# A change to a kernel

A Trainium2 kernel in raw Bass. Each change is traced through the code before it is run; then its result is given, and at the end why.

## The inputs

From the reference program:

~~~python
kernel_name = 'mk_seq_postln_d2_jaxref_r4_2a3e0e'
~~~

The reference program's inputs, by name, type and shape:

~~~text
L0_attn_x: float32 [8, 512, 256]
L0_attn_Wq: float32 [256, 256]
L0_attn_Wk: float32 [256, 256]
L0_attn_Wv: float32 [256, 256]
L0_attn_Wo: float32 [256, 256]
L0_ffn_w_red: float32 [256, 16]
L0_ffn_wg: float32 [8, 16]
L0_ffn_W1: float32 [8, 256, 512]
L0_ffn_b1: float32 [8, 512]
L0_ffn_W2: float32 [8, 512, 256]
L0_ffn_b2: float32 [8, 256]
L1_attn_qkv_w: float32 [256, 768]
L1_attn_qkv_b: float32 [768]
L1_attn_rq_w: float32 [256, 64]
L1_attn_rq_b: float32 [64]
L1_attn_rkv_w: float32 [256, 128]
L1_attn_rkv_b: float32 [128]
L1_attn_rout_w: float32 [64, 256]
L1_attn_rout_b: float32 [256]
L1_attn_out_w: float32 [256, 256]
L1_attn_out_b: float32 [256]
L1_attn_gl_w: float32 [16, 1]
L1_attn_gr_w: float32 [16, 1]
L1_ffn_ln_g: float32 [256]
L1_ffn_ln_b: float32 [256]
L1_ffn_bn_g: float32 [256]
L1_ffn_bn_b: float32 [256]
L1_ffn_bn_mean: float32 [256]
L1_ffn_bn_var: float32 [256]
L1_ffn_Wr: float32 [256, 8]
L1_ffn_br: float32 [8]
L1_ffn_W_down: float32 [8, 256, 64]
L1_ffn_b_down: float32 [8, 64]
L1_ffn_W_up: float32 [8, 64, 256]
L1_ffn_b_up: float32 [8, 256]
~~~

## The kernel

This version passes the check below. Parts that the changes do not touch are left out, as marked.

~~~python
import concourse.bass as bass
from concourse import mybir
from contextlib import ExitStack
f32 = mybir.dt.float32
bf16 = mybir.dt.bfloat16
i32 = mybir.dt.int32
u32 = mybir.dt.uint32
ALU = mybir.AluOpType
ACT = mybir.ActivationFunctionType
AX = mybir.AxisListType
P = 128
B, S, D = 8, 512, 256
H, HD = 16, 16
NT = S // P
KC = D // P
# ... lines 16 to 21 left out
LAT, CH = 64, S // 64
LH = 4
LD = LH * HD
NEG = -1e30
# ... lines 26 to 32 left out
NG = H // GH
VW = 32
# ... lines 35 to 50 left out
    def step(self, ins):
        ins.then_inc(self.sem, 1)
        self.n += 1
    def settle(self):
        self.eng.wait_ge(self.sem, self.n)
def spread(ap, n, count):
    return ap.rearrange("p (r c) -> p r c", r=1).to_broadcast([P, count, n])
CONST = {"id": P, "mS0": P, "mT0": P, "tri": P, "less": E}
# ... lines 59 to 67 left out
        self.at, n, free = {}, [0] * count, list(range(count))
        for kind, b, i, j in seq:
# ... lines 70 to 77 left out
class Causal:
    AT = {0: 0, 3: 512, 1: 640, 2: 1024}
# ... lines 80 to 83 left out
def schedule0():
    plan, out = Causal, []
    def at(time, kind, b, i=0, j=0):
        out.append((time, len(out), kind, b, i, j))
    for b in range(B):
        g0 = NG * b
# ... lines 90 to 137 left out
def layer0_attention(nc, m, g, a, w, xs_dram, park):
# ... lines 139 to 151 left out
    with ExitStack() as ctx:
        def sb(name, shape, dt=f32):
            return ctx.enter_context(nc.sbuf_tensor(f"first_{name}", shape, dt))
        QS, KS = [sb(f"q_stack{i}", [P, H, S], bf16) for i in range(2)], [sb(f"k_stack{i}", [P, H, S], bf16) for i in range(2)]
        PT = m["arena"][:, :].rearrange("p (s w) -> p s w", s=plan.SLOTS)
        V = [sb(f"values{i}", [P, NT, H, VW]) for i in range(2)]
        xT = [sb(f"xT{i}", [P, KC, S]) for i in range(2)]
        halves, parts = sb("halves", [P, 2, 2, S]), sb("parts", [P, 2, 3, S], bf16)
        OT, A, AT = sb("OT", [P, NG, S]), sb("attended", [P, NT, D]), sb("attendedT", [P, KC, S])
        nm, MB, MS = sb("maxima", [P, NG, NT, GH]), sb("m_parts", [P, NG, NT, 3 * GH], bf16), sb("m_turned", [3 * GH, 2, S], bf16)
        zero = sb("zero", [P, XW])
        rec, st, mv = sb("recips", [P, NT, H]), sb("stats", [P, NT, 6]), sb("mean_var", [P, NT, 2])
        ve, rstd = sb("var_eps", [P, NT]), sb("rstd", [P, NT])
        x_all = g["x_all"]
        lp = Loop(nc, ctx, ["xt0", "xt1", "v_set", "k_set", "zero_set", "cleared", "qk_ps", "summed", "hi", "rest", "mid", "lo",
                            "park0", "park1", "stack0", "stack1", "v_ps", "s_ps", "s_max", "split", "m_ps", "m_dma0", "m_dma1",
                            "m_dma2", "m_dma3", "c_ps", "exps", "pv_ps", "o_in", "o_ps", "a_ps", "y_ps", "var", "rstd",
                            "x_new", "xn_ps", "lg_ps", "read0", "read1", "dve_chain"] + [f"x{b}" for b in range(B)])
# ... lines 170 to 175 left out
        def is_read(eng, use):
            bank, before = work[use]
            eng.wait_ge(read[bank], before + 1)
        with nc.Block(no_gpsimd_drain=True) as block:
# ... lines 180 to 220 left out
            def _(pe):
                def claim(use):
                    bank, before = work[use]
                    if before:
                        pe.wait_ge(read[bank], before)
                    return wk[bank]
                for kind, b, i, j in seq:
                    q, k = QS[b % 2], KS[b % 2]
                    if kind == "qk":
# ... lines 230 to 232 left out
                        lo = j * 2 * D + i * P
# ... lines 234 to 265 left out
                    elif kind == "exp":
# ... lines 267 to 274 left out
                        lo = 0
# ... lines 276 to 288 left out
                    elif kind == "values":
# ... lines 290 to 299 left out
                        for kt in (2 * j, 2 * j + 1):
                            lo = plan.AT[kt]
# ... lines 302 to 342 left out
            def _(act):
                for kind, b, i, j in seq:
# ... lines 345 to 367 left out
                    elif kind == "exp":
                        n = (NG * b + i) * NEXP + j
                        heads, tiles = plan.EXP[j]
                        each, lo = sum(S - kt * P for kt in tiles), plan.AT[tiles[0]]
# ... lines 372 to 385 left out
                        name, sem = ("turn_a", "a_ps") if kind == "a_in" else ("turn_x", "xn_ps")
# ... lines 387 to 436 left out
                                dve.tensor_copy(part, nm[:, i, :, :]).then_inc(lp["split"], 1)
# ... lines 438 to 463 left out
                        dve.tensor_scalar(ve[:, :], mv[:, :, 1], EPS, None, ALU.add).then_inc(lp["var"], 1)
# ... lines 465 to 495 left out
                        pool.tensor_tensor(rstd[:, :], ve[:, :], m["half"][:, 0:NT], ALU.pow).then_inc(lp["rstd"], 1)
        lp.clear()
def route(nc, m, g, a, w, late, xs_dram):
    with ExitStack() as ctx:
        def sb(name, shape, dt=f32):
            return ctx.enter_context(nc.sbuf_tensor(name, shape, dt))
# ... lines 502 to 509 left out
        which = sb("which", [P, TILES])
# ... lines 511 to 519 left out
        sems = Loop(nc, ctx, ["dve_chain", "low", "exp", "hot", "ranked", "placed"])
        scattered = ctx.enter_context(nc.semaphore("scattered"))
        ps = m["ps"]
        with nc.Block() as block:
# ... lines 524 to 537 left out
            def _(pe):
                pe.wait_ge(sems["hot"], 1)
                flat = oneb[:, :, :].rearrange("p t e -> p (t e)")
# ... lines 541 to 544 left out
                ch = Chain(dve, sems["dve_chain"])
                def step(ins):
                    ch.step(ins)
                    ch.settle()
# ... lines 549 to 615 left out
def experts(nc, m, g, w, xs_dram, ys_dram):
    NX, NY = 12, 4
    with ExitStack() as ctx:
        def sb(name, shape, dt=f32):
            return ctx.enter_context(nc.sbuf_tensor(f"expert_{name}", shape, dt))
# ... lines 621 to 625 left out
        ve, rstd = sb("var_eps", [P, NY]), sb("rstd", [P, NY])
        lp = Loop(nc, ctx, [f"x_in{i}" for i in range(NX)] + [f"y_out{i}" for i in range(NY)]
                  + ["x_ps", "x_turned", "h_ps", "near", "h_sum", "h_act", "y_ps", "y_read", "var", "rstd", "y_new", "dve_chain"])
        ps, pair = m["ps"], m["pair"]
        with nc.Block(no_gpsimd_drain=True) as block:
# ... lines 631 to 644 left out
            def _(pe):
# ... lines 646 to 653 left out
                def up(j):
# ... lines 655 to 707 left out
                    pool.tensor_tensor(rstd[:, k:k + 1], ve[:, k:k + 1], m["half"][:, 0:1], ALU.pow).then_inc(lp["rstd"], 1)
            @block.vector
            def _(dve):
                ch = Chain(dve, lp["dve_chain"])
                dve.wait_ge(w["loaded"], 16 * (KC + FC + 2))
                for s in range(MT + 2):
# ... lines 714 to 728 left out
                    if 1 <= s < MT + 1:
# ... lines 730 to 745 left out
                        dve.tensor_scalar(ve[:, k:k + 1], mv[:, k, 1:2], EPS, None, ALU.add).then_inc(lp["var"], 1)
        lp.clear()
class Local:
    AT = {0: 0, 1: 256, 2: 512, 3: 768}
# ... lines 750 to 752 left out
def schedule1():
    plan, out = Local, []
    def at(time, kind, b, i=0, j=0):
        out.append((time, len(out), kind, b, i, j))
    for b in range(B):
        g0 = NG * b
        at(g0 - 8.02, "gather", b)
        for c in range(KC):
            at(g0 - 7.6 + 0.1 * c, "turn_x", b, c)
# ... lines 762 to 768 stand in the diff
            t = g0 - 7 + i
            at(t + 0.02, "qk", b, i)
            for n, kind in enumerate(("hi", "rest", "mid", "lo", "park")):
                at(t + 0.09 + 0.09 * n, kind, b, i)
        at(g0 - 3.5, "stack", b)
        at(g0 - 0.95, "rq", b)
        at(g0 - 0.85, "rq_in", b)
# ... lines 776 to 788 stand in the diff
        at(g0 + 0.3, "l_sum", b)
        at(g0 + 0.45, "l_p", b)
        for g in range(NG):
            t = g0 + g
# ... lines 793 to 796 left out
            at(t - 0.68, "turned", b, g)
            at(t - 0.68 + 0.03, "send", b, g)
            for u in range(len(plan.EXP)):
                at(t + (u + 0.2) / len(plan.EXP), "exp", b, g, u)
            for j in range(2):
# ... lines 802 to 831 stand in the diff
        at(t + 2.94, "r_exp", b)
        at(t + 3.0, "choose", b)
        at(t + 3.1, "near", b)
        at(t + 3.2, "h", b)
        at(t + 3.3, "h_in", b)
        at(t + 3.97, "store", b)
    return [item[2:] for item in sorted(out)]
def layer1(nc, m, g, ys_dram, park, out_dram):
    plan, seq = Local, schedule1()
# ... lines 841 to 847 stand in the diff
        return [(readers[kind], b, i)] if kind in readers else []
    work = Banks(seq, takes, frees, 3)
    w, at = {}, 0
# ... lines 851 to 853 left out
    for k in ("qkv", "out", "rq", "rkv", "wr", "down"):
        w[k] = w[k].rearrange("p (c n) -> p c n", c=KC)
    with ExitStack() as ctx:
        def sb(name, shape, dt=f32):
            return ctx.enter_context(nc.sbuf_tensor(f"second_{name}", shape, dt))
        QS, KS = [sb(f"q_stack{i}", [P, H, S], bf16) for i in range(2)], [sb(f"k_stack{i}", [P, H, S], bf16) for i in range(2)]
# ... lines 860 to 876 stand in the diff
        rl, re, rsum, rgate = sb("router_logits", [P, E1]), sb("router_exp", [P, E1]), sb("router_sum", [P, 1]), sb("router_gate", [P, 1])
        rm, rw, idx = sb("router_max", [P, 1]), sb("router_which", [P, 1]), sb("router_idx", [P, 1], i32)
        down, b_down, hT = sb("down_near", [P, KC, F1]), sb("b_down_near", [F1, 1]), sb("h_downT", [F1 + 1, S])
        masks, lat = g["logits"][:, :, :].rearrange("p t e -> p (t e)").bitcast(bf16), sb("mask_l", [P, NT, LAT], bf16)
        mS, mT = masks[:, 0:2 * P], masks[:, 2 * P:4 * P]
# ... lines 882 to 889 stand in the diff
        mx, wk = m["ps"][0:2], m["ps"][2:4] + [m["pair"][1][:, 0:S]]
        ex, pv = [m["pair"][0][:, 0:S], m["pair"][0][:, S:2 * S]], m["pair"][1][:, S:2 * S]
        def slot(b, g, hh):
            return (GH * (NG * b + g) + hh) % plan.SLOTS
        def is_read(eng, *use):
            bank, before = work[use]
            eng.wait_ge(read[bank], before + 1)
        def per_head(ap):
            return ap.rearrange("p (n o) -> p n o", o=1).to_broadcast([P, NT * LH, LAT])
        with nc.Block(no_gpsimd_drain=True) as block:
            @block.sync
            def _(sp):
                for kind, b, i, j in seq:
                    k = 4 * b + i
                    if kind == "park":
                        sp.wait_ge(lp["lo"], k + 1)
# ... lines 906 to 931 left out
            def _(pe):
                def claim(*use):
                    bank, before = work[use]
                    if before:
                        pe.wait_ge(read[bank], before)
                    return wk[bank]
                pe.wait_ge(m["late_in"], 16)
                pe.wait_ge(lp["masks"], 3)
                for kind, b, i, j in seq:
# ... lines 941 to 948 left out
                    elif kind == "pool":
                        bank, each = claim("pool", b, 0), P // CH
                        for c in range(KC):
                            for t in range(NT):
                                lo = c * LAT + t * each
# ... lines 954 to 976 left out
                    elif kind == "rvr":
                        pe.wait_ge(lp["bd"], b + 1)
# ... lines 979 to 984 left out
                    elif kind == "ls":
                        is_read(pe, "rq", b, 0)
                        bank = claim("ls", b, i)
                        for n in range(2):
                            t, o = 2 * i + n, bank[:, n * D:(n + 1) * D]
                            pe.matmul(o, rqT[:, t * P:(t + 1) * P], BD[0:LD, :, :].rearrange("p h l -> p (h l)"), start=True, stop=True)
# ... lines 991 to 996 stand in the diff
                        for t in range(NT):
                            ins = pe.transpose(bank[:, t * P:(t + 1) * P],
                                               LS[:, t, 2 * i:2 * i + 2, :].rearrange("p h l -> p (h l)"), m["idf"][:, :])
                        ins.then_inc(lp["lt_ps"], 1)
                    elif kind == "r":
# ... lines 1002 to 1010 left out
                        ins.then_inc(lp["r_ps"], 1)
# ... lines 1012 to 1039 left out
                    elif kind == "exp":
# ... lines 1041 to 1048 left out
                        lo, width = 0, min(2, NT - tiles[-1]) * P
# ... lines 1050 to 1057 left out
                    elif kind == "values":
# ... lines 1059 to 1066 left out
                        for kt in (2 * j, 2 * j + 1):
                            lo, q0, q1 = plan.AT[kt], kt * P, min(S, (kt + 2) * P)
# ... lines 1069 to 1072 left out
                        if j == 1:
                            ins.then_inc(lp["pv_ps"], 1)
                    elif kind == "turn_o":
                        pe.wait_ge(lp["o_in"], NG * (b + 1))
                        bank = claim("turn_o", b, i)
                        for gr in range(NG):
                            ins = pe.transpose(bank[:, gr * P:(gr + 1) * P], OT[:, gr, i * P:(i + 1) * P], m["idf"][:, :])
                        ins.then_inc(lp["o_ps"], 1)
                    elif kind == "turn_a":
# ... lines 1082 to 1088 stand in the diff
                        is_read(pe, "turn_a", b, 1)
# ... lines 1090 to 1097 stand in the diff
                        bank = claim("turn_z", b, i)
                        for t in range(NT):
                            ins = pe.transpose(bank[:, t * P:(t + 1) * P], z[:, t, i * P:(i + 1) * P], m["idf"][:, :])
                        ins.then_inc(lp["z_ps"], 1)
                    elif kind == "rl":
                        pe.wait_ge(lp["zb"], b + 1)
# ... lines 1104 to 1124 left out
            def _(act):
                act.wait_ge(m["late_in"], 16)
                for kind, b, i, j in seq:
                    k, x = 4 * b + i, xr[b % NXR]
                    if kind in readers:
                        bank = wk[work[readers[kind], b, i][0]]
                        free = read[work[readers[kind], b, i][0]]
                    if kind == "x_in":
# ... lines 1133 to 1138 stand in the diff
                        if b >= 1:
                            act.wait_ge(lp["rkv_ps"], b)
                        act.activation(pooled[:, :], bank[:, 0:KC * LAT], ACT.Copy).then_inc(free, 1)
                    elif kind == "rkv_in":
                        act.wait_ge(lp["rkv_ps"], b + 1)
                        if b >= 2:
                            act.wait_ge(lp["bd"], b - 1)
                        act.activation(rkvT[b % 2][:, :], bank[:, 0:LAT], ACT.Identity, bias=w["b_rkv"], scale=1.0 / CH).then_inc(free, 1)
# ... lines 1147 to 1152 left out
                    elif kind == "rq_in":
# ... lines 1154 to 1156 left out
                        act.activation(rqT[:, :], bank[0:LD, :], ACT.Identity, bias=w["b_rq"][0:LD, :]).then_inc(free, 1)
                    elif kind == "rvr_in":
                        act.wait_ge(lp["rvr_ps"], b + 1)
                        if b >= 1:
                            act.wait_ge(lp["r_ps"], 2 * b)
                        act.activation(RVR[:, :], bank[:, :], ACT.Copy).then_inc(free, 1)
                    elif kind == "l_exp":
                        is_read(act, "ls", b, 0)
                        is_read(act, "ls", b, 1)
                        act.activation(LS[:, :, :, :], LS[:, :, :, :], ACT.Exp, scale=SCALE).then_inc(lp["l_exp"], 1)
# ... lines 1167 to 1173 stand in the diff
                        if NG * b + i >= 2:
                            act.wait_ge(lp[f"m_dma{(i + 2) % NG}"], 48 * (b + (1 if i >= 2 else 0)))
                        act.activation(MS[:, i % 2, :], bank[0:3 * GH, 0:S // 2].bitcast(bf16), ACT.Copy).then_inc(free, 1)
                    elif kind == "exp":
                        n = (NG * b + i) * NEXP + j
                        heads, tiles = plan.EXP[j]
                        lo, each = plan.AT[tiles[0]], len(tiles) * min(2, NT - tiles[-1]) * P
                        act.wait_ge(lp["c_ps"], n + 1)
                        behind = NG * b + i - (2 if heads[-1] < 2 else 1)
                        if behind >= 0:
                            act.wait_ge(lp["pv_ps"], behind + 1)
                        s = slot(b, i, heads[0])
                        act.activation(PT[:, s:s + len(heads), lo:lo + each],
                                       ex[n % 2][:, 0:len(heads) * each].rearrange("p (h q) -> p h q", h=len(heads)),
                                       ACT.Exp, scale=SCALE).then_inc(lp["exps"], 1)
                    elif kind == "o_in":
                        act.wait_ge(lp["pv_ps"], NG * b + i + 1)
                        if b >= 1 and i == 0:
                            act.wait_ge(lp["o_ps"], NT * b)
# ... lines 1193 to 1199 stand in the diff
                            act.wait_ge(lp["h_ps"], b)
                        act.activation(AT[:, i, :], bank[:, :], ACT.Copy).then_inc(free, 1)
                    elif kind == "new":
                        act.wait_ge(lp["nb"], b + 1)
                        for t in range(2):
                            ins = act.activation(z[:, t, :], x[:, t, :], ACT.Identity, bias=nb[:, t:t + 1], scale=rstd[:, 1, t:t + 1])
                        ins.then_inc(lp["z"], 1)
                    elif kind == "z_in":
                        act.wait_ge(lp["z_ps"], KC * b + i + 1)
                        act.wait_ge(lp["y_ps"], 2 * (b + 1))
                        act.activation(AT[:, i, :], bank[:, :], ACT.Identity, bias=w["ln_b"][:, i:i + 1], scale=w["ln_g"][:, i:i + 1],
                                       accum_out=zsum[:, i:i + 1]).then_inc(free, 1)
                    elif kind == "r_exp":
                        act.wait_ge(lp["rl"], b + 1)
                        act.activation(re[:, :], rl[:, :], ACT.Exp, accum_out=rsum[:, 0:1]).then_inc(lp["r_exp"], 1)
                    elif kind == "near":
                        act.wait_ge(lp["idx"], b + 1)
# ... lines 1217 to 1227 left out
                    elif kind == "new2":
                        act.wait_ge(lp["nb2"], b + 1)
                        for t in range(2):
                            ins = act.activation(x[:, t, :], x[:, t, :], ACT.Identity, bias=nb[:, t:t + 1], scale=rstd[:, 0, t:t + 1])
                        ins.then_inc(lp["new2"], 1)
            @block.vector
            def _(dve):
                ch = Chain(dve, lp["dve_chain"])
                def step(ins):
                    ch.step(ins)
                    ch.settle()
# ... lines 1239 to 1241 left out
                    ch.settle()
                    for t in range(NT):
                        ch.step(dve.bn_aggr(mv[:, t, :], st[:, t, :]))
                    ch.settle()
# ... lines 1246 to 1255 stand in the diff
                step(dve.tensor_tensor(bn_c[:, :], w["bn_b"], bn_c[:, :], ALU.subtract))
                step(dve.tensor_scalar(bn_a[:, :], bn_a[:, :], 1.0 / S, None, ALU.mult))
                for kind, b, i, j in seq:
                    k, x = 4 * b + i, xr[b % NXR]
                    if kind in readers:
                        bank = wk[work[readers[kind], b, i][0]]
                        free = read[work[readers[kind], b, i][0]]
                    if kind == "rest":
                        dve.wait_ge(lp["hi"], k + 1)
                        if k >= 2:
                            dve.wait_ge(lp["lo"], k - 1)
                        dve.scalar_tensor_tensor(out=rests[:, k % 2, :], in0=bank[:, :], scalar=w["b_qk"][:, i:i + 1],
                                                 in1=parts[:, k % 2, 0, :], op0=ALU.add, op1=ALU.subtract).then_inc(free, 1)
                    elif kind == "lo":
                        dve.wait_ge(lp["mid"], k + 1)
                        dve.tensor_tensor(parts[:, k % 2, 2, :], rests[:, k % 2, :], parts[:, k % 2, 1, :], ALU.subtract)\
                            .then_inc(lp["lo"], 1)
# ... lines 1273 to 1279 left out
                    elif kind == "lsub":
# ... lines 1281 to 1286 left out
                        dve.tensor_tensor(LS[:, 2 * i:2 * i + 2, :, :].rearrange("p t h l -> p (t h) l"), o,
                                          low.rearrange("p (n o) -> p n o", o=1).to_broadcast([P, 2 * LH, LAT]), ALU.add)\
                            .then_inc(free, 1)
                    elif kind == "l_sum":
                        dve.wait_ge(lp["l_exp"], b + 1)
                        step(dve.tensor_reduce(lsum[:, :], LS[:, :, :, :].rearrange("p t h l -> p (t h) l"), AX.X, ALU.add))
                        step(dve.tensor_scalar(lsum[:, :], lsum[:, :], -1.0 / NEG, None, ALU.max))
                        dve.reciprocal(lrec[:, :], lsum[:, :]).then_inc(lp["l_rec"], 1)
                    elif kind == "r_in":
# ... lines 1296 to 1301 stand in the diff
                            dve.wait_ge(lp["pv_ps"], NG * b)
                        elif i == 0:
                            dve.wait_ge(lp["v_set"], 1)
                        dve.tensor_tensor(V[:, 2 * i:2 * i + 2, :, 0:HD], bank[:, :].rearrange("p (t h c) -> p t h c", t=2, c=HD),
                                          spread(w["b_v"], D, 2).rearrange("p t (h c) -> p t h c", c=HD), ALU.add).then_inc(free, 1)
                    elif kind == "max":
# ... lines 1308 to 1310 left out
                        dve.tensor_reduce(nm[:, i, qt, heads[0]:heads[0] + len(heads)],
                                          mx[n % 2][:, :].rearrange("p (h k) -> p h k", h=len(heads)),
                                          AX.X, ALU.max, negate=True).then_inc(lp["s_max"], 1)
                    elif kind == "split":
                        dve.wait_ge(lp["s_max"], NMAX * (NG * b + i + 1))
# ... lines 1316 to 1318 left out
                        for r in range(3):
                            part = MB[:, i, :, r * GH:(r + 1) * GH]
                            if r < 2:
                                step(dve.tensor_copy(part, nm[:, i, :, :]))
                                step(dve.tensor_tensor(nm[:, i, :, :], nm[:, i, :, :], part, ALU.subtract))
                            else:
                                dve.tensor_copy(part, nm[:, i, :, :]).then_inc(lp["split"], 1)
                    elif kind == "norm":
                        dve.wait_ge(lp["o_ps"], NT * b + i + 1)
# ... lines 1328 to 1358 stand in the diff
                        is_read(dve, "out", b, 0)
                        is_read(dve, "out", b, 1)
                        stats(x)
                        dve.tensor_scalar(ve[:, 0, :], mv[:, :, 1], EPS, None, ALU.add)
                        dve.tensor_scalar(ve[:, 1, :], mv[:, :, 1], 1.0 + EPS, EPS * EPS, ALU.mult, ALU.add).then_inc(lp["var"], 1)
                    elif kind == "nb":
                        dve.wait_ge(lp["rstd"], b + 1)
                        dve.scalar_tensor_tensor(out=nb[:, :], in0=mv[:, 0:2, 0], scalar=-1.0, in1=rstd[:, 1, 0:2],
                                                 op0=ALU.mult, op1=ALU.mult).then_inc(lp["nb"], 1)
# ... lines 1368 to 1370 left out
                    elif kind == "zb":
# ... lines 1372 to 1375 left out
                        dve.tensor_copy(zB[:, :, :], zbn[:, :].rearrange("p (c o) -> p c o", o=1).to_broadcast([P, KC, P]))\
                            .then_inc(lp["zb"], 1)
# ... lines 1378 to 1382 left out
                        dve.tensor_scalar(rl[:, :], rl[:, :], rm[:, 0:1], None, ALU.add).then_inc(lp["rl"], 1)
                    elif kind == "choose":
# ... lines 1385 to 1389 left out
                        dve.tensor_scalar(idx[:, :], rw[:, :], float(E1), None, ALU.add).then_inc(lp["idx"], 1)
                    elif kind == "fin":
                        dve.wait_ge(lp["u_ps"], 2 * b + i + 1)
                        dve.wait_ge(lp["new"], b + 1)
                        dve.scalar_tensor_tensor(out=x[:, 2 * i:2 * i + 2, :], in0=bank[:, :].rearrange("p (t c) -> p t c", c=D),
                                                 scalar=rgate[:, 0:1], in1=x[:, 2 * i:2 * i + 2, :], op0=ALU.mult, op1=ALU.add)\
                            .then_inc(free, 1)
                    elif kind == "stats2":
# ... lines 1398 to 1400 left out
                        dve.tensor_scalar(ve[:, 0, :], mv[:, :, 1], EPS, None, ALU.add).then_inc(lp["var2"], 1)
                    elif kind == "nb2":
                        dve.wait_ge(lp["rstd2"], b + 1)
                        dve.scalar_tensor_tensor(out=nb[:, :], in0=mv[:, 0:2, 0], scalar=-1.0, in1=rstd[:, 0, 0:2],
# ... lines 1405 to 1411 stand in the diff
                pool.wait_ge(lp["bn"], 1)
                pool.tensor_tensor(bn_a[:, :], bn_a[:, :], m["half"][:, 0:KC], ALU.pow).then_inc(lp["bn"], 1)
                for kind, b, i, j in seq:
                    k, x = 4 * b + i, xr[b % NXR]
                    if kind == "gather":
                        if b >= NXR:
                            pool.wait_ge(lp[f"stored{b % NXR}"], 16 * (b // NXR))
                        for t in range(NT):
                            n = b * NT + t
# ... lines 1421 to 1430 stand in the diff
                            .then_inc(lp["mid"], 1)
                    elif kind == "l_p":
# ... lines 1433 to 1454 stand in the diff
                                           m["half"][:, :], ALU.pow).then_inc(lp["rstd"], 1)
                    elif kind == "new_x":
                        pool.wait_ge(lp["z"], 2 * (b + 1))
                        for t in range(NT):
                            ins = pool.tensor_scalar(x[:, t, :], x[:, t, :], mv[:, t, 0:1], rstd[:, 0, t:t + 1], ALU.subtract, ALU.mult)
                        ins.then_inc(lp["new"], 1)
                    elif kind == "new2":
                        pool.wait_ge(lp["rstd2"], b + 1)
                        for t in range(2, NT):
                            ins = pool.tensor_scalar(x[:, t, :], x[:, t, :], mv[:, t, 0:1], rstd[:, 0, t:t + 1], ALU.subtract, ALU.mult)
                        ins.then_inc(lp["new2"], 1)
                    elif kind == "root2":
                        pool.wait_ge(lp["var2"], b + 1)
                        pool.tensor_tensor(rstd[:, 0, :], ve[:, 0, :], m["half"][:, 0:NT], ALU.pow).then_inc(lp["rstd2"], 1)
def program(nc, a, out):
    with ExitStack() as ctx:
        def sb(name, shape, dt=f32):
            return ctx.enter_context(nc.sbuf_tensor(name, shape, dt))
# ... lines 1473 to 1475 left out
        flat, at, m = sum(CONST.values()), 0, {}
# ... lines 1477 to 1481 left out
        m["half"] = sb("minus_half", [P, 2 * NT])
# ... lines 1483 to 1486 left out
        with ExitStack() as early:
            g["x_all"] = early.enter_context(nc.sbuf_tensor("x_all", [P, TILES, XW], f32))
            with ExitStack() as inner:
# ... lines 1490 to 1493 left out
                with ExitStack() as setup:
# ... lines 1495 to 1499 left out
                    loaded, steps, sqs, roots, normed, turned, put, folded = (
# ... lines 1501 to 1574 left out
def late_weights(x, const, turn):
# ... lines 1576 to 1582 left out
    qkv, b = x["L1_attn_qkv_w"], x["L1_attn_qkv_b"]
# ... lines 1584 to 1627 left out
~~~

## The check

Each version is built for the chip and then run in the instruction-level simulator with its race detector on. The run must end, and the outputs must be finite and agree with the reference within bounds. A version can fail by a data race, a semaphore race, a deadlock, NaN or inf, wrong values, a read of memory that it has not written, or a refusal by the build. The simulator fills memory that was never written with NaN and refuses most reads of bytes that still belong to an earlier tile. The race detector takes semaphore waits and drains, with what follows from them, as order. Queue order serves between TensorE's matmuls and transposes, except in the row-tile case below; on another engine it does not order a compute instruction's write after an earlier compute instruction's read, whatever the distance. It also counts as data races, when nothing orders them, two engines on one PSUM bank and 32-partition quadrant, reads included; two matmuls from different row tiles of one tiling mode into one bank and quadrant; and two Pool instructions in which different Q7 cores both read or both write the same 16 partitions, the cores being counted from each operand's start partition. A wait on an engine's compute instruction covers its earlier compute instructions. Most reads of SBUF or PSUM bytes last written under another tensor's name are refused, padding included.

## Change 1, to the kernel above

~~~diff
--- before.py
+++ after.py
@@ -762,7 +762,6 @@
             at(g0 - 7.5 + 0.1 * c, "x_in", b, c)
         at(g0 - 7.38, "pool", b)
         at(g0 - 7.28, "pool_in", b)
-        at(g0 - 7.25, "xres", b)
         at(g0 - 7.18, "rkv", b)
         at(g0 - 7.08, "rkv_in", b)
         for i in range(4):
@@ -776,13 +775,17 @@
         at(g0 - 0.8, "bd", b)
         at(g0 - 0.6, "rvr", b)
         at(g0 - 0.5, "rvr_in", b)
+        at(g0 + 0.43, "vg", b)
+        at(g0 + 0.5, "vg_in", b)
+        at(g0 + 1.48, "rg", b)
+        at(g0 + 1.56, "rg_in", b)
         for i in range(2):
             at(g0 - 0.4 + 0.25 * i, "ls", b, i)
             at(g0 - 0.3 + 0.25 * i, "lsub", b, i)
             at(g0 + 0.19 + 0.1 * i, "v", b, i)
             at(g0 + 0.28 + 0.1 * i, "v_in", b, i)
-            at(g0 + 1.2 + 0.1 * i, "lt", b, i)
-            at(g0 + 1.3 + 0.1 * i, "lt_in", b, i)
+            at(g0 + 0.8 + 0.1 * i, "lt", b, i)
+            at(g0 + 0.9 + 0.1 * i, "lt_in", b, i)
             at(g0 + 1.6 + 0.12 * i, "r", b, i)
             at(g0 + 1.7 + 0.12 * i, "r_in", b, i)
         at(g0 + 0.1, "l_exp", b)
@@ -802,30 +805,27 @@
                 at(t + 1.12 + 0.06 * j, "values", b, g, j)
             at(t + 1.25, "o_in", b, g)
         t = g0 + NG
-        at(t - 1.9, "u_r", b)
         for i in range(NT):
             at(t + 0.32 + 0.1 * i, "turn_o", b, i)
             at(t + 0.41 + 0.1 * i, "norm", b, i)
-        at(t + 0.8, "u_l", b)
-        at(t + 0.95, "u_add", b)
-        at(t + 1.0, "diff", b)
-        at(t + 1.1, "g_sum", b)
-        at(t + 1.15, "g_exp", b)
-        at(t + 1.22, "gate", b)
-        at(t + 1.3, "mix", b)
+        at(t + 0.75, "g_sum", b)
+        at(t + 0.8, "g_exp", b)
+        at(t + 0.84, "diff", b)
+        at(t + 0.95, "gate", b)
+        at(t + 1.05, "mix", b)
         for c in range(KC):
-            at(t + 1.45 + 0.1 * c, "turn_a", b, c)
-            at(t + 1.55 + 0.1 * c, "a_in", b, c)
-            at(t + 1.76 + 0.1 * c, "out", b, c)
-            at(t + 1.84 + 0.1 * c, "add", b, c)
+            at(t + 1.26 + 0.1 * c, "turn_a", b, c)
+            at(t + 1.35 + 0.1 * c, "a_in", b, c)
+            at(t + 1.66 + 0.1 * c, "out", b, c)
+            at(t + 1.74 + 0.1 * c, "add", b, c)
             at(t + 2.4 + 0.1 * c, "turn_z", b, c)
             at(t + 2.48 + 0.1 * c, "z_in", b, c)
             at(t + 3.42 + 0.1 * c, "up", b, c)
             at(t + 3.5 + 0.1 * c, "fin", b, c)
         for n, kind in enumerate(("stats", "root", "nb", "new")):
-            at(t + 2.0 + 0.1 * n, kind, b)
+            at(t + 1.88 + 0.1 * n, kind, b)
             at(t + 3.65 + 0.08 * n, kind + "2", b)
-        at(t + 2.32, "new_x", b)
+        at(t + 2.24, "new_x", b)
         at(t + 2.7, "zb", b)
         at(t + 2.8, "rl", b)
         at(t + 2.88, "rl_in", b)
@@ -841,7 +841,7 @@
     NMAX, NEXP, NXR = len(plan.MAX), len(plan.EXP), 4
     readers = {"x_in": "turn_x", "pool_in": "pool", "rkv_in": "rkv", "rq_in": "rq", "rvr_in": "rvr", "lsub": "ls", "lt_in": "lt",
                "r_in": "r", "rest": "qk", "v_in": "v", "turned": "turn", "norm": "turn_o", "a_in": "turn_a", "add": "out",
-               "z_in": "turn_z", "rl_in": "rl", "h_in": "h", "fin": "up"}
+               "z_in": "turn_z", "rl_in": "rl", "h_in": "h", "fin": "up", "vg_in": "vg", "rg_in": "rg"}
     def takes(kind, b, i, j):
         return [(kind, b, i)] if kind in readers.values() else []
     def frees(kind, b, i, j):
@@ -860,17 +860,19 @@
         PT, V = sb("probs", [P, plan.SLOTS, plan.WIDTH]), sb("values", [P, NT, H, VW])
         xr, xT = [sb(f"x{i}", [P, NT, D]) for i in range(NXR)], [sb(f"xT{i}", [P, KC, S]) for i in range(2)]
         rests, parts = sb("rests", [P, 2, S]), sb("parts", [P, 2, 3, S], bf16)
-        OT, A, AT, R = sb("OT", [P, NG, S]), sb("attended", [P, NT, D]), sb("turned", [P, KC, S]), sb("remote", [P, NT, D])
+        OT, A, AT, R = sb("OT", [P, NG, S]), sb("attended", [P, NT, H, HD + 2]), sb("turned", [P, KC, S]), sb("remote", [P, NT, D])
         nm, MB, MS = sb("maxima", [P, NG, NT, GH]), sb("m_parts", [P, NG, NT, 3 * GH], bf16), sb("m_turned", [3 * GH, 2, S], bf16)
-        den, rec = sb("sums", [P, NT, H]), sb("recips", [P, NT, H])
+        rec = sb("recips", [P, NT, H])
         st, mv, ve = sb("stats", [P, NT, 6]), sb("mean_var", [P, NT, 2]), sb("var_eps", [P, 2, NT])
         rstd, nb = sb("rstd", [P, 2, NT]), sb("minus_mean", [P, 2])
         pooled, rkvT = sb("pooled", [P, KC * LAT]), [sb(f"rkvT{i}", [P, LAT]) for i in range(2)]
         BD, RVR, rqT = sb("block_diagonal", [P, LH, LAT]), sb("rv_rout", [P, 2 * D]), sb("rqT", [LD, S])
         LS, LT = sb("latent", [P, NT, LH, LAT]), sb("latentT", [P, 2, S])
         lm, lsum, lrec = sb("latent_max", [P, NT * LH]), sb("latent_sum", [P, NT * LH]), sb("latent_rec", [P, NT * LH])
-        u1, u2 = sb("gate_local", [P, NT * D]), LT[:, :, :].rearrange("p i s -> p (i s)")
-        z = u1[:, :].rearrange("p (t c) -> p t c", c=D)
+        z = sb("normed", [P, NT, D])
+        mixed = z[:, :, :].rearrange("p t (h c) -> p t h c", c=HD)
+        wvg, rout_g, b_vg, b_rg = sb("wv_gate", [P, KC, H]), sb("rout_gate", [P, H]), sb("bv_gate", [P, H]), sb("brout_gate", [P, H])
+        RVG, Rg, one_row = sb("rv_gate", [P, 2, H]), sb("remote_gate", [P, NT, H]), sb("one_row", [1, P])
         gs, ge = sb("gate_sum", [P, NT * H]), sb("gate_exp", [P, NT * H])
         zsum, zbn, zB = sb("z_sum", [P, KC]), sb("z_bn", [P, KC]), sb("z_bn_cols", [P, KC, P])
         bn_a, bn_c = sb("bn_scale", [P, KC]), sb("bn_shift", [P, KC])
@@ -882,8 +884,8 @@
         lp = Loop(nc, ctx, ["x_ps", "pool_ps", "rkv_ps", "rq_ps", "rvr_ps", "ls_ps", "lt_ps", "r_ps", "qk_ps", "v_ps", "s_ps", "m_ps",
                             "c_ps", "pv_ps", "o_ps", "a_ps", "y_ps", "z_ps", "rl_ps", "h_ps", "u_ps", "masks", "k_set", "v_set",
                             "h_set", "bn", "l_exp", "hi", "exps", "o_in", "g_exp", "z", "new", "r_exp", "near", "new2", "bd", "l_rec",
-                            "lo", "s_max", "split", "u_r", "u_l", "u", "g_sum", "gate", "mixed", "var", "nb", "zb", "rl", "idx", "var2",
-                            "nb2", "mid", "l_p", "rstd", "rstd2", "xres", "park0", "park1", "stack0", "stack1", "read0", "read1",
+                            "lo", "s_max", "split", "gates_set", "rv_gate", "g_sum", "gate", "mixed", "var", "nb", "zb", "rl", "idx", "var2",
+                            "nb2", "mid", "l_p", "rstd", "rstd2", "vg_ps", "rg_ps", "park0", "park1", "stack0", "stack1", "read0", "read1",
                             "read2", "dve_chain"]
                   + [f"m_dma{i}" for i in range(NG)] + [f"x{i}" for i in range(NXR)] + [f"stored{i}" for i in range(NXR)])
         read = [lp["read0"], lp["read1"], lp["read2"]]
@@ -991,6 +993,30 @@
                             ins = pe.matmul(o, m["idb"][:, :], spread(lat[:, t, :], LAT, LH), start=False, stop=True,
                                             skip_group_check=True)
                         ins.then_inc(lp["ls_ps"], 1)
+                    elif kind == "vg":
+                        if b == 0:
+                            pe.wait_ge(lp["gates_set"], 4)
+                        pe.wait_ge(lp["bd"], b + 1)
+                        bank = claim("vg", b, 0)
+                        for t in range(NT):
+                            for c in range(KC):
+                                pe.matmul(bank[:, t * H:(t + 1) * H], xT[b % 2][:, c, t * P:(t + 1) * P], wvg[:, c, :],
+                                          start=(c == 0), stop=(c == KC - 1))
+                        for n in range(2):
+                            ins = pe.matmul(bank[:, (NT + n) * H:(NT + n + 1) * H],
+                                            BD[LD:2 * LD, 2 * n:2 * n + 2, :].rearrange("p h l -> p (h l)"),
+                                            rout_g[LD:2 * LD, :], start=True, stop=True)
+                        ins.then_inc(lp["vg_ps"], 1)
+                    elif kind == "rg":
+                        is_read(pe, "lt", b, 0)
+                        is_read(pe, "lt", b, 1)
+                        pe.wait_ge(lp["rv_gate"], b + 1)
+                        bank = claim("rg", b, 0)
+                        for t in range(NT):
+                            for n in range(2):
+                                ins = pe.matmul(bank[:, t * H:(t + 1) * H], LT[:, n, t * P:(t + 1) * P], RVG[:, n, :],
+                                                start=(n == 0), stop=(n == 1))
+                        ins.then_inc(lp["rg_ps"], 1)
                     elif kind == "lt":
                         pe.wait_ge(lp["l_p"], b + 1)
                         bank = claim("lt", b, i)
@@ -1082,7 +1108,7 @@
                         pe.wait_ge(lp["mixed"], b + 1)
                         bank = claim("turn_a", b, i)
                         for t in range(NT):
-                            ins = pe.transpose(bank[:, t * P:(t + 1) * P], A[:, t, i * P:(i + 1) * P], m["idf"][:, :])
+                            ins = pe.transpose(bank[:, t * P:(t + 1) * P], z[:, t, i * P:(i + 1) * P], m["idf"][:, :])
                         ins.then_inc(lp["a_ps"], 1)
                     elif kind == "out":
                         is_read(pe, "turn_a", b, 0)
@@ -1090,8 +1116,11 @@
                         bank = claim("out", b, i)
                         for t in (2 * i, 2 * i + 1):
                             for c in range(KC):
-                                ins = pe.matmul(bank[:, (t % 2) * D:(t % 2 + 1) * D], AT[:, c, t * P:(t + 1) * P],
-                                                w["out"][:, c, :], start=(c == 0), stop=(c == KC - 1))
+                                pe.matmul(bank[:, (t % 2) * D:(t % 2 + 1) * D], AT[:, c, t * P:(t + 1) * P],
+                                          w["out"][:, c, :], start=(c == 0 and t == 2 * i), stop=True, skip_group_check=True)
+                        ins = pe.matmul(bank[:, :], one_row[:, :],
+                                        w["b_out"][0:1, :].rearrange("p (r c) -> p r c", r=1).to_broadcast([1, 2, D]),
+                                        start=False, stop=True, skip_group_check=True)
                         ins.then_inc(lp["y_ps"], 1)
                     elif kind == "turn_z":
                         pe.wait_ge(lp["z"], 2 * (b + 1))
@@ -1133,6 +1162,7 @@
                         act.wait_ge(lp["x_ps"], KC * b + i + 1)
                         if b >= 2:
                             act.wait_ge(lp["v_ps"], 2 * (b - 1))
+                            act.wait_ge(lp["vg_ps"], b - 1)
                         act.activation(xT[b % 2][:, i, :], bank[:, :], ACT.Copy).then_inc(free, 1)
                     elif kind == "pool_in":
                         act.wait_ge(lp["pool_ps"], b + 1)
@@ -1167,7 +1197,8 @@
                     elif kind == "lt_in":
                         act.wait_ge(lp["lt_ps"], 2 * b + i + 1)
                         if b >= 1:
-                            act.wait_ge(lp["u"], b)
+                            act.wait_ge(lp["r_ps"], 2 * b)
+                            act.wait_ge(lp["rg_ps"], b)
                         act.activation(LT[:, i, :], bank[:, :], ACT.Copy).then_inc(free, 1)
                     elif kind == "turned":
                         act.wait_ge(lp["m_ps"], NG * b + i + 1)
@@ -1193,7 +1224,7 @@
                         act.activation(OT[:, i, :], pv[:, :], ACT.Copy).then_inc(lp["o_in"], 1)
                     elif kind == "g_exp":
                         act.wait_ge(lp["g_sum"], b + 1)
-                        act.activation(ge[:, :], gs[:, :], ACT.Exp).then_inc(lp["g_exp"], 1)
+                        act.activation(ge[:, :], gs[:, :], ACT.Exp, scale=-1.0).then_inc(lp["g_exp"], 1)
                     elif kind == "a_in":
                         act.wait_ge(lp["a_ps"], KC * b + i + 1)
                         if b >= 1:
@@ -1246,10 +1277,23 @@
                 for i in range(2):
                     ins = dve.memset(KS[i][ROWS:KROWS, :, :].bitcast(i32), ONES)
                 ins.then_inc(lp["k_set"], 1)
+                dve.memset(one_row[:, :], 1.0)
                 dve.memset(hT[F1:F1 + 1, :], 1.0).then_inc(lp["h_set"], 1)
                 dve.wait_ge(m["late_in"], 16)
                 for mask, k in ((mS, "mS1"), (mT, "mT1"), (lat[:, :, :].rearrange("p t l -> p (t l)"), "lat")):
                     dve.tensor_copy(mask, w[k]).then_inc(lp["masks"], 1)
+                flat = z[:, :, :].rearrange("p t c -> p (t c)")
+                for done, (out, src, gate, n) in enumerate(((wvg[:, :, :].rearrange("p k h -> p (k h)"), w["qkv"][:, :, 2 * D:3 * D], "gl", KC),
+                                          (rout_g[:, :], w["rout"].rearrange("p (k n) -> p k n", k=1), "gr", 1),
+                                          (b_vg[:, :], w["b_v"].rearrange("p (k n) -> p k n", k=1), "gl", 1),
+                                          (b_rg[:, :], w["b_rout"].rearrange("p (k n) -> p k n", k=1), "gr", 1))):
+                    if done:
+                        dve.wait_ge(lp["gates_set"], done)
+                    by_head = flat[:, 0:n * D].rearrange("p (k h c) -> p k h c", k=n, c=HD)
+                    for k in range(n):
+                        step(dve.tensor_tensor(by_head[:, k], src[:, k, :].rearrange("p (h c) -> p h c", c=HD), spread(w[gate], HD, H), ALU.mult))
+                    dve.tensor_reduce(out, flat[:, 0:n * D].rearrange("p (g c) -> p g c", c=HD), AX.X, ALU.add).then_inc(lp["gates_set"], 1)
+                dve.wait_ge(lp["gates_set"], 4)
                 dve.wait_ge(lp["bn"], 2)
                 step(dve.tensor_tensor(bn_a[:, :], bn_a[:, :], w["bn_g"], ALU.mult))
                 step(dve.tensor_tensor(bn_c[:, :], bn_a[:, :], w["bn_mean"], ALU.mult))
@@ -1296,6 +1340,20 @@
                         dve.wait_ge(lp["r_ps"], 2 * b + i + 1)
                         dve.tensor_tensor(R[:, 2 * i:2 * i + 2, :], bank[:, :].rearrange("p (t c) -> p t c", c=D),
                                           spread(w["b_rout"], D, 2), ALU.add).then_inc(free, 1)
+                    elif kind == "vg_in":
+                        dve.wait_ge(lp["vg_ps"], b + 1)
+                        if b >= 1:
+                            dve.wait_ge(lp["rg_ps"], b)
+                            dve.wait_ge(lp["pv_ps"], NG * b)
+                        else:
+                            dve.wait_ge(lp["v_set"], 1)
+                        dve.tensor_copy(RVG[:, :, :], bank[:, NT * H:(NT + 2) * H].rearrange("p (n h) -> p n h", h=H)).then_inc(lp["rv_gate"], 1)
+                        dve.tensor_tensor(V[:, :, :, HD + 1], bank[:, 0:NT * H].rearrange("p (t h) -> p t h", h=H),
+                                          spread(b_vg[:, :], H, NT), ALU.add).then_inc(free, 1)
+                    elif kind == "rg_in":
+                        dve.wait_ge(lp["rg_ps"], b + 1)
+                        dve.tensor_tensor(Rg[:, :, :], bank[:, 0:NT * H].rearrange("p (t h) -> p t h", h=H),
+                                          spread(b_rg[:, :], H, NT), ALU.add).then_inc(free, 1)
                     elif kind == "v_in":
                         dve.wait_ge(lp["v_ps"], 2 * b + i + 1)
                         if b >= 1:
@@ -1328,31 +1386,35 @@
                         if b >= 1 and i == 0:
                             dve.wait_ge(lp["a_ps"], KC * b)
                         o = bank[:, :].rearrange("p (h c) -> p h c", c=VW)
-                        step(dve.tensor_scalar(den[:, i, :], o[:, :, HD], -1.0 / NEG, None, ALU.max))
-                        step(dve.reciprocal(rec[:, i, :], den[:, i, :]))
-                        dve.tensor_tensor(A[:, i, :].rearrange("p (h c) -> p h c", c=HD), o[:, :, 0:HD],
-                                          rec[:, i, :].rearrange("p (h c) -> p h c", c=1).to_broadcast([P, H, HD]), ALU.mult)\
+                        step(dve.tensor_scalar(rec[:, i, :], o[:, :, HD], -1.0 / NEG, None, ALU.max))
+                        step(dve.reciprocal(rec[:, i, :], rec[:, i, :]))
+                        dve.tensor_tensor(A[:, i, :, :], o[:, :, 0:HD + 2],
+                                          rec[:, i, :].rearrange("p (h c) -> p h c", c=1).to_broadcast([P, H, HD + 2]), ALU.mult)\
                             .then_inc(free, 1)
+                    elif kind == "g_sum":
+                        for t in range(NT):
+                            is_read(dve, "turn_o", b, t)
+                        is_read(dve, "rg", b, 0)
+                        dve.tensor_tensor(gs[:, :].rearrange("p (t h) -> p t h", h=H), A[:, :, :, HD + 1], Rg[:, :, :], ALU.add)\
+                            .then_inc(lp["g_sum"], 1)
                     elif kind == "diff":
-                        dve.wait_ge(lp["u_l"], b + 1)
-                        step(dve.tensor_tensor(A[:, :, :], A[:, :, :], R[:, :, :], ALU.subtract))
-                    elif kind == "g_sum":
-                        dve.wait_ge(lp["u"], b + 1)
-                        dve.tensor_reduce(gs[:, :], u1[:, :].rearrange("p (n c) -> p n c", c=HD), AX.X, ALU.add, negate=True)\
-                            .then_inc(lp["g_sum"], 1)
+                        for half in range(2):
+                            is_read(dve, "r", b, half)
+                        step(dve.tensor_tensor(A[:, :, :, 0:HD], A[:, :, :, 0:HD], R[:, :, :].rearrange("p t (h c) -> p t h c", c=HD),
+                                               ALU.subtract))
                     elif kind == "gate":
                         dve.wait_ge(lp["g_exp"], b + 1)
                         step(dve.tensor_scalar(ge[:, :], ge[:, :], 1.0, None, ALU.add))
                         dve.reciprocal(gs[:, :], ge[:, :]).then_inc(lp["gate"], 1)
                     elif kind == "mix":
                         dve.wait_ge(lp["gate"], b + 1)
-                        mixed = A[:, :, :].rearrange("p t (h c) -> p (t h) c", c=HD)
-                        step(dve.tensor_tensor(mixed, mixed, gs[:, :].rearrange("p (n o) -> p n o", o=1).to_broadcast([P, NT * H, HD]),
-                                               ALU.mult))
-                        dve.tensor_tensor(A[:, :, :], A[:, :, :], R[:, :, :], ALU.add).then_inc(lp["mixed"], 1)
+                        if b >= 1:
+                            dve.wait_ge(lp["z_ps"], KC * b)
+                        step(dve.tensor_tensor(mixed, A[:, :, :, 0:HD], gs[:, :].rearrange("p (t h o) -> p t h o", h=H, o=1)
+                                               .to_broadcast([P, NT, H, HD]), ALU.mult))
+                        dve.tensor_tensor(z[:, :, :], z[:, :, :], R[:, :, :], ALU.add).then_inc(lp["mixed"], 1)
                     elif kind == "add":
                         dve.wait_ge(lp["y_ps"], 2 * b + i + 1)
-                        dve.wait_ge(lp["xres"], b + 1)
                         dve.tensor_tensor(x[:, 2 * i:2 * i + 2, :], bank[:, :].rearrange("p (t c) -> p t c", c=D),
                                           x[:, 2 * i:2 * i + 2, :], ALU.add).then_inc(free, 1)
                     elif kind == "stats":
@@ -1405,7 +1467,7 @@
                                                  op0=ALU.mult, op1=ALU.mult).then_inc(lp["nb2"], 1)
             @block.gpsimd
             def _(pool):
-                pool.memset(V[:, :, :, HD + 1:VW], 0.0)
+                pool.memset(V[:, :, :, HD + 2:VW], 0.0)
                 pool.memset(V[:, :, :, HD:HD + 1], 1.0).then_inc(lp["v_set"], 1)
                 pool.wait_ge(m["late_in"], 16)
                 pool.tensor_scalar(bn_a[:, :], w["bn_var"], EPS, 1.0, ALU.add, ALU.mult).then_inc(lp["bn"], 1)
@@ -1421,10 +1483,6 @@
                             pool.indirect_dma_start(x[:, t, :], None, ys_dram,
                                                     bass.IndirectOffsetOnAxis(ap=g["place"][:, n:n + 1], axis=0))\
                                 .then_inc(lp[f"x{b % NXR}"], 16)
-                    elif kind == "xres":
-                        pool.wait_ge(lp["x_ps"], KC * (b + 1))
-                        pool.wait_ge(lp["pool_ps"], b + 1)
-                        pool.tensor_tensor(x[:, :, :], x[:, :, :], spread(w["b_out"], D, NT), ALU.add).then_inc(lp["xres"], 1)
                     elif kind == "mid":
                         is_read(pool, "qk", b, i)
                         pool.tensor_scalar(parts[:, k % 2, 1, :], rests[:, k % 2, :], 1.0, 0.0, ALU.mult, ALU.add)\
@@ -1433,22 +1491,6 @@
                         pool.wait_ge(lp["l_rec"], b + 1)
                         flat = LS[:, :, :, :].rearrange("p t h l -> p (t h) l")
                         pool.tensor_tensor(flat, flat, per_head(lrec[:, :]), ALU.mult).then_inc(lp["l_p"], 1)
-                    elif kind == "u_r":
-                        is_read(pool, "r", b, 0)
-                        is_read(pool, "r", b, 1)
-                        pool.tensor_tensor(u2.rearrange("p (n c) -> p n c", c=HD), R[:, :, :].rearrange("p t (h c) -> p (t h) c", c=HD),
-                                           spread(w["gr"], HD, NT * H), ALU.mult).then_inc(lp["u_r"], 1)
-                    elif kind == "u_l":
-                        for t in range(NT):
-                            is_read(pool, "turn_o", b, t)
-                        if b >= 1:
-                            pool.wait_ge(lp["z_ps"], KC * b)
-                        pool.tensor_tensor(u1[:, :].rearrange("p (n c) -> p n c", c=HD), A[:, :, :].rearrange("p t (h c) -> p (t h) c", c=HD),
-                                           spread(w["gl"], HD, NT * H), ALU.mult).then_inc(lp["u_l"], 1)
-                    elif kind == "u_add":
-                        pool.wait_ge(lp["u_r"], b + 1)
-                        pool.wait_ge(lp["u_l"], b + 1)
-                        pool.tensor_tensor(u1[:, :], u1[:, :], u2, ALU.add).then_inc(lp["u"], 1)
                     elif kind == "root":
                         pool.wait_ge(lp["var"], b + 1)
                         pool.tensor_tensor(rstd[:, :, :].rearrange("p n t -> p (n t)"), ve[:, :, :].rearrange("p n t -> p (n t)"),
~~~

### Trace

1. Hunks in order.
 - 762: "xres" is dropped from the schedule.
 - 776: "vg", "vg_in", "rg", "rg_in" are added, and lt/lt_in move from g0+1.2 to g0+0.8.
 - 802: u_r, u_l, u_add are dropped. g_sum, g_exp, diff, gate, mix, turn_a, out, add, stats and new_x come earlier.
 - 841: two more users of the three work banks.
 - 860: A becomes [P,NT,H,18], `den`, `u1`, `u2` go, z gets its own tensor. wvg, rout_g, b_vg, b_rg, RVG, Rg, one_row are new.
 - 882: semaphores u_r, u_l, u, xres are replaced by gates_set, rv_gate, vg_ps, rg_ps.
 - 991 to 1090: PE gets vg and rg, turn_a reads z, and out adds a bias matmul.
 - 1133 to 1193: ACT x_in waits vg_ps, lt_in waits r_ps and rg_ps, g_exp uses scale -1.
 - 1246 to 1328: DVE folds the gate weights and gets vg_in, rg_in and a new norm/g_sum/diff/mix. add loses its xres wait.
 - 1405 to 1433: Pool memset starts at HD+2, and the blocks xres, u_r, u_l, u_add go.

2. Does the work-bank plan still fit three banks? Take time modulo 4 from g0. At 0.43 the holders are turn_x0 (0.40 to 0.50), turn_o1 (0.42 to 0.51) and vg (0.43 to 0.50), which is three. turn_x1 wants a bank at 0.50. vg_in of batch b is at exactly g0+0.5. turn_x of b+2 is (g0+8-7.6)+0.1, which is 0.5 or a hair above, and on a tie the smaller `len(out)` wins. That is vg_in, appended two batches earlier. So at least one bank is free. Around 0.8 to 0.92, lt0, rkv and lt1 make three at most. At 1.48 rg is alone, and at 1.66 to 1.84 r and out hold two. It fits, as far as the printed times go.

3. Out group, i=0. t=0,c=0 has start=True and clears the bits of the whole bank. t=0,c=1 adds. t=1,c=0 finds clear bits in columns 256:512 and overwrites, and c=1 adds. The bias matmul with K=1 then finds every bit set and adds b_out once. This is the PSUM rule of the Trainium skill: flags 0 overwrite where the bit is clear and add where it is set. one_row is written by DVE before the three `masks` increments, and PE does `pe.wait_ge(lp["masks"], 3)`. The value is right, since xres added the same vector once.

4. Fold of the gates. Each pass writes at most 2*256 columns of z, settles, reduces to 16 or 32 values, and the next pass waits `gates_set` at 1, 2, 3. `dve.wait_ge(lp["gates_set"], 4)` ends it. PE waits 4 at vg for b=0. The algebra is linear: column 17 of V carries V·gl, and norm divides it by the same sum. RVG = rv·rout_g plus b_rg gives the remote part. g_sum is no longer negated, but exp has scale -1. That agrees.

5. vg_in sits at 0.50, after v_in at 0.28/0.38, while values reads V at 1.12. Is column 17 covered? The values waits are left out. PE claims between are turn_o at 0.52 and 0.62 (b≥1), lt at 0.8 and 0.9, and for early batches turn_x, pool, rkv, qk. A claim on the bank vg used waits for its read count, so these reuses order vg_in before values, in any plausible rotation of three banks. The bank-picking lines are left out, so this stays likely, not proved.

6. xT overwrite: x_in for b=2 waits `vg_ps` ≥ 1, the vg of b=0, then rewrites xT[0]. b=7 waits 6, which is vg of b=5. Closed. LT: lt_in of b waits r_ps 2b and rg_ps b, both readers of b-1. RVG: vg_in waits rg_ps b. Rg: rg(b+1) on PE follows turn_a(b), which waited mixed, which follows g_sum(b). R: r(b+1) at 1.6 follows turn_a(b) at 1.26 on PE, so r_ps implies mixed. z: mix waits z_ps KC*b, and new writes z only after y_ps.

7. Removed blocks and their waits. DVE used to wait `u_l` in diff and `u` in g_sum. Those were Pool instructions at t+0.8 and t+0.95, with t=g0+4. What else did they order? Pool runs new2 of batch b-1 at (t-4)+3.65+0.24 = t-0.11, reading `mv[:, t, 0:1]` and `rstd[:, 0, t:t + 1]` for tiles 2 and 3. DVE stats(b) at t+1.88 rewrites mv through `bn_aggr(mv[:, t, :], ...)`. Its waits are only `is_read(dve, "out", b, 0)` and `is_read(dve, "out", b, 1)`, which are DVE's own add reads. The old wait on u_l(b) covered Pool's earlier new2(b-1). Is there another path now?

8. Middle trips. For b=0 to 5, Pool runs mid for batch b+2, i=3, at t+0.27. DVE lo does `dve.wait_ge(lp["mid"], k + 1)` at t+0.36. That covers new2(b-1). For b=6 (t=28) there is no batch 8, but Pool runs l_p(7) at 28.45, and PE lt(7) at 28.8 waits `l_p` 8. PE then does out(6), and DVE add waits y_ps. Covered through PE.

9. Last trip, b=7, t=32. Pool new2(6) is at 31.89. Pool's list after it: no gather, no mid, no l_p (all belong to batches ≤7 and are past), then root(7) at 33.98. root(7) waits `var` from DVE, which comes after stats(7). So between 31.89 and 33.88 Pool signals nothing except `new2` itself. Who waits new2? DVE norm, g_sum, g_exp's partner gate, diff, mix and add are printed: o_ps, a_ps, work reads, g_exp, gate, z_ps, y_ps, and DVE's own dve_chain. None names new2 or a later Pool count. PE turn_o, turn_a and out wait o_in, mixed and work reads. ACT o_in, g_exp and a_in wait pv_ps, o_ps, g_sum, a_ps, h_ps. The store waits are left out, but no printed step of batch 7 between new2(6) and stats waits on a store. rstd2(7), that is root2(6) at 31.73, is waited by nb2(6), but it precedes new2(6) in Pool's queue and does not cover it.

10. So DVE's write of mv in stats(7) has no order after Pool's read of mv[:, 2:4, 0] in new2(6). Likewise root(7) on Pool writes `rstd` after new2(6) read rstd[:, 0, 2:4] on the same queue, and a write after an earlier read is not ordered by that queue. The Trainium skill likewise says Pool's cores do not wait for each other between instructions. The former path Pool u_l(7) → DVE diff → stats → var → root is exactly what is gone.

11. Remaining places. g_sum reads A column 17 while diff writes columns 0:16, so no byte is shared. add without xres: y_ps implies the PE transposes of x are done. Both hold.

12. Ranking. The unordered mv access in the last batch follows from the printed lines on every schedule, with real timing far apart but no wait between. No deadlock, value or space fault stands ahead of it. Forecast: the race detector reports a data race on mean_var (or rstd) between Pool's new2 of batch 6 and the statistics of batch 7.

Verdict before the run: it fails with a data race (chance of passing: 13 in 100).

### Result

The version failed with a data race.

~~~text
RaceCondition: Single-core race (core 0)
WRITE(second_mean_var) without proper synchronization with prior op READ(second_mean_var) which is Pool instruction #287, but this WRITE is only synchronized with Pool instructions through #286.
Prior Instruction I-22214 :  PL TensorScalarPtr wait:S[rstd2]>=7 out=[dt.float32@second_x2_set+512:[[1024, 128], [1, 256]]] in=[dt.float32@second_x2_set+512:[[1024, 128], [1, 256]], dt.float32@second_mean_var_set+4:[[8, 128], [1, 1]], dt.float32@second_rstd_set+2:[[8, 128], [1, 1]]] op0=AluOpType.subtract reverse0=False op1=AluOpType.mult reverse1=False apply_transpose=False is_tensor_scalar_addr=False is_scalar_tensor_tensor=False is_tensor_tensor_scan=False negate_second_output=False 
Current Instruction I-21891 : DVE BNStatsAggregate out=[dt.float32@second_mean_var_set+4:[[8, 128], [1, 2]]] in=[dt.float32@second_stats_set+12:[[24, 128], [1, 6]]]  update:S[dve_chain]++1
~~~

## Trying a fix

Steps 9 and 10 found this fault. The READ is Pool's `new2` for batch 6, tile 2 (`second_x2`, `rstd2` >= 7, offset +4). The WRITE is batch 7's `bn_aggr` of that tile, ordered only through Pool #286. The statistics need a wait on `new2`.

~~~diff
--- before.py
+++ after.py
@@ -1419,4 +1419,6 @@
                                           x[:, 2 * i:2 * i + 2, :], ALU.add).then_inc(free, 1)
                     elif kind == "stats":
+                        if b >= 1:
+                            dve.wait_ge(lp["new2"], 2 * b)
                         is_read(dve, "out", b, 0)
                         is_read(dve, "out", b, 1)
~~~

ACT and Pool each add one to `new2` per batch, so 2 * b covers both engines' work on batch b-1. The write of `rstd` in `root` follows through `var`. Both waited blocks sit near t-0.11, ahead of `stats` at t+1.88, so no cycle is expected. Increments of batch b follow `stats2`. The remaining risk is a hidden second race, chiefly column 17 of V against `values`, whose waits are left out. Chance of passing: 84 in 100.

The patched version passed the check.

The run confirms that the wait closes the race; the patched version was not run on a chip. It cures the fault: `new2` ≥ 2 * b is reached only when both engines have finished batches 0 to b-1, and the rest of the change stays. The new wait stops `stats(b)` from overlapping `new2(b-1)`, which other paths already forbade for batches up to 6. The write of `rstd` in `root` is mended too, through `var`.

## Why change 1 failed

The deciding rule is the check's: a write on one engine needs a path of semaphore waits or drains after another engine's read of the same bytes, however far apart in time. Before the change, `diff` waiting for `u_l` of the same batch supplied it, also in the last batch. The Trainium skill's overview calls unsynchronised access by independent engines a real hazard, so a chip is exposed too, though nothing shown here tells whether the two would in fact overlap.

The trace in hindsight. The forecast was right, by the real cause. Steps 7 to 9 decided it, and they hold: the deleted `u_l` wait, the surviving paths for earlier batches, and the missing one for batch 7.

In step 10 the sentence about Pool cores lends nothing, since both instructions there start at partition 0 and each core keeps its own partitions. The rule on a write after an earlier read in one queue carries the half of that step about `rstd`.

Step 10's second fault, the rewrite of `rstd`, is not in the message.

Step 4 leaves a factor out of the remote part: `rg` multiplies `LT` by `RVG`, and `rg_in` adds `b_rg` to that product.

Step 2 rested on printed times only, and step 5 on the left-out bank picking and `values` waits. The pass of the patched version shows no fault at either place, though it does not show which wait orders column 17 of V.

To carry over. When a change deletes an engine's block together with the waits on it, list which earlier instructions of that engine those waits also covered, and retrace each for every batch, the last ones with most care, since work issued for later batches no longer supplies a path there.
